# Final residual sum and layernorm: third term moved into the PSUM accumulation, with statistics and scaling read from PSUM

A Trainium2 kernel in raw Bass, reviewed for correctness before it was run.

## The reference

~~~python
import numpy as np
import jax
import jax.numpy as jnp
def _softmax(x, axis=-1):
    return jax.nn.softmax(x, axis=axis)
def _gelu(x):
    return jax.nn.gelu(x, approximate=True)
def _silu(x):
    return jax.nn.silu(x)
def _sigmoid(x):
    return jax.nn.sigmoid(x)
def _layernorm(x, axis=-1, eps=1e-05):
    m = jnp.mean(x, axis=axis, keepdims=True)
    v = jnp.var(x, axis=axis, keepdims=True)
    return (x - m) / jnp.sqrt(v + eps)
def _scatter_add(tgt, idx, src, axis=0):
    return tgt.at[idx].add(src)
def _segment_sum(src, seg, n):
    return jax.ops.segment_sum(src, seg, n)
kernel_name = 'mk_seq_postln_d1_jaxref_r8_c46488'
def setup_inputs(seed: int=0):
    np.random.seed(seed)
    _w = jnp.asarray
    def _L0_attn_setup():
        import jax, jax.numpy as jnp
        import numpy as np
        B, L, D_MODEL, D_STATE, D_HIDDEN = (4, 512, 128, 32, 512)
        RMIN, RMAX, MAX_PHASE = (0.8, 0.95, 2.0 * np.pi)
        def _lru_scan(lam, Bu):
            lam_b = jnp.broadcast_to(lam, Bu.shape)
            def comb(a, b):
                return (a[0] * b[0], b[0] * a[1] + b[1])
            _, states = jax.lax.associative_scan(comb, (lam_b, Bu), axis=1)
            return states
        def _reference_tuple_inner(x3d, nu_log, theta_log, B_re, B_im, C_re, C_im, D_mat, W1, W2, res_logit):
            lam = jnp.exp(-jnp.exp(nu_log) + 1j * jnp.exp(theta_log))
            gamma = jnp.sqrt(1.0 - jnp.abs(lam) ** 2)
            Bn = gamma[:, None] * (B_re + 1j * B_im)
            Bu = jnp.einsum('bld,nd->bln', x3d.astype(jnp.complex64), Bn)
            states = _lru_scan(lam.astype(jnp.complex64), Bu)
            y = jnp.einsum('bln,mn->blm', states, C_re + 1j * C_im).real + jnp.einsum('bld,md->blm', x3d, D_mat)
            z = jax.nn.gelu(y @ W1) @ W2
            out = x3d + jax.nn.sigmoid(res_logit) * z
            st = states[:, -1]
            return (out, st)
        key = jax.random.key(seed)
        ks = jax.random.split(key, 10)
        u1 = jax.random.uniform(ks[0], (D_STATE,))
        u2 = jax.random.uniform(ks[1], (D_STATE,))
        nu_log = jnp.log(-0.5 * jnp.log(u1 * (RMAX ** 2 - RMIN ** 2) + RMIN ** 2))
        theta_log = jnp.log(MAX_PHASE * u2)
        B_re = jax.random.normal(ks[2], (D_STATE, D_MODEL)) / np.sqrt(2.0 * D_MODEL)
        B_im = jax.random.normal(ks[3], (D_STATE, D_MODEL)) / np.sqrt(2.0 * D_MODEL)
        C_re = jax.random.normal(ks[4], (D_MODEL, D_STATE)) / np.sqrt(D_STATE)
        C_im = jax.random.normal(ks[5], (D_MODEL, D_STATE)) / np.sqrt(D_STATE)
        D_mat = jax.random.normal(ks[6], (D_MODEL, D_MODEL)) / np.sqrt(D_MODEL)
        W1 = jax.random.normal(ks[7], (D_MODEL, D_HIDDEN)) * np.sqrt(2.0 / D_MODEL)
        W2 = jax.random.normal(ks[8], (D_HIDDEN, D_MODEL)) * np.sqrt(2.0 / D_HIDDEN)
        res_logit = jnp.asarray(-1.0, dtype=jnp.float32)
        x3d = jax.random.normal(ks[9], (B, L, D_MODEL), dtype=jnp.float32)
        return {'x3d': x3d, 'nu_log': nu_log, 'theta_log': theta_log, 'B_re': B_re, 'B_im': B_im, 'C_re': C_re, 'C_im': C_im, 'D_mat': D_mat, 'W1': W1, 'W2': W2, 'res_logit': res_logit}
    _L0_attn_in = _L0_attn_setup()
    def _L0_ffn_setup():
        import jax, jax.numpy as jnp
        import numpy as np
        TOP_K = 2
        key = jax.random.key(seed)
        ks = jax.random.split(key, 6)
        B, S, D, E, H = (4, 256, 128, 8, 512)
        x = jax.random.normal(ks[0], (B, S, D), dtype=jnp.float32)
        Wg = jax.random.normal(ks[1], (D, E), dtype=jnp.float32) * 0.02
        W1 = jax.random.normal(ks[2], (E, D, H), dtype=jnp.float32) * 0.02
        b1 = jnp.zeros((E, H), dtype=jnp.float32)
        W2 = jax.random.normal(ks[3], (E, H, D), dtype=jnp.float32) * 0.02
        b2 = jnp.zeros((E, D), dtype=jnp.float32)
        return {'x': x, 'Wg': Wg, 'W1': W1, 'b1': b1, 'W2': W2, 'b2': b2}
    _L0_ffn_in = _L0_ffn_setup()
    _d = {'L0_attn_x3d': _L0_attn_in['x3d'], 'L0_attn_nu_log': _L0_attn_in['nu_log'], 'L0_attn_theta_log': _L0_attn_in['theta_log'], 'L0_attn_B_re': _L0_attn_in['B_re'], 'L0_attn_B_im': _L0_attn_in['B_im'], 'L0_attn_C_re': _L0_attn_in['C_re'], 'L0_attn_C_im': _L0_attn_in['C_im'], 'L0_attn_D_mat': _L0_attn_in['D_mat'], 'L0_attn_W1': _L0_attn_in['W1'], 'L0_attn_W2': _L0_attn_in['W2'], 'L0_attn_res_logit': _L0_attn_in['res_logit'], 'L0_ffn_Wg': _L0_ffn_in['Wg'], 'L0_ffn_W1': _L0_ffn_in['W1'], 'L0_ffn_b1': _L0_ffn_in['b1'], 'L0_ffn_W2': _L0_ffn_in['W2'], 'L0_ffn_b2': _L0_ffn_in['b2']}
    _x0 = _d['L0_attn_x3d']
    _d['L0_attn_x3d'] = jax.random.normal(jax.random.fold_in(jax.random.key(seed), 1), (16, 256, 128), dtype=_x0.dtype)
    del _x0
    return _d
def reference(L0_attn_x3d, L0_attn_nu_log, L0_attn_theta_log, L0_attn_B_re, L0_attn_B_im, L0_attn_C_re, L0_attn_C_im, L0_attn_D_mat, L0_attn_W1, L0_attn_W2, L0_attn_res_logit, L0_ffn_Wg, L0_ffn_W1, L0_ffn_b1, L0_ffn_W2, L0_ffn_b2):
    def _L0_attn_ref(x3d, nu_log, theta_log, B_re, B_im, C_re, C_im, D_mat, W1, W2, res_logit):
        import jax, jax.numpy as jnp
        import numpy as np
        B, L, D_MODEL, D_STATE, D_HIDDEN = (4, 512, 128, 32, 512)
        RMIN, RMAX, MAX_PHASE = (0.8, 0.95, 2.0 * np.pi)
        def _lru_scan(lam, Bu):
            lam_b = jnp.broadcast_to(lam, Bu.shape)
            def comb(a, b):
                return (a[0] * b[0], b[0] * a[1] + b[1])
            _, states = jax.lax.associative_scan(comb, (lam_b, Bu), axis=1)
            return states
        def _reference_tuple_inner(x3d, nu_log, theta_log, B_re, B_im, C_re, C_im, D_mat, W1, W2, res_logit):
            lam = jnp.exp(-jnp.exp(nu_log) + 1j * jnp.exp(theta_log))
            gamma = jnp.sqrt(1.0 - jnp.abs(lam) ** 2)
            Bn = gamma[:, None] * (B_re + 1j * B_im)
            Bu = jnp.einsum('bld,nd->bln', x3d.astype(jnp.complex64), Bn)
            states = _lru_scan(lam.astype(jnp.complex64), Bu)
            y = jnp.einsum('bln,mn->blm', states, C_re + 1j * C_im).real + jnp.einsum('bld,md->blm', x3d, D_mat)
            z = jax.nn.gelu(y @ W1) @ W2
            out = x3d + jax.nn.sigmoid(res_logit) * z
            st = states[:, -1]
            return (out, st)
        return _reference_tuple_inner(x3d, nu_log, theta_log, B_re, B_im, C_re, C_im, D_mat, W1, W2, res_logit)[0]
    def _L0_ffn_ref(x, Wg, W1, b1, W2, b2):
        import jax, jax.numpy as jnp
        import numpy as np
        TOP_K = 2
        B, S, D = x.shape
        E = Wg.shape[1]
        xf = x.reshape(-1, D)
        T = xf.shape[0]
        logits = xf @ Wg
        probs = jax.nn.softmax(logits, axis=-1)
        weights, indices = jax.lax.top_k(probs, TOP_K)
        cw = jnp.zeros((T, E), dtype=x.dtype).at[jnp.arange(T)[:, None], indices].set(weights)
        out = jnp.zeros_like(xf)
        for e in range(E):
            h = jax.nn.gelu(xf @ W1[e] + b1[e], approximate=False)
            y = h @ W2[e] + b2[e]
            out = out + y * cw[:, e:e + 1]
        return out.reshape(B, S, D)
    x = L0_attn_x3d
    x = _layernorm(x + _L0_attn_ref(x, L0_attn_nu_log, L0_attn_theta_log, L0_attn_B_re, L0_attn_B_im, L0_attn_C_re, L0_attn_C_im, L0_attn_D_mat, L0_attn_W1, L0_attn_W2, L0_attn_res_logit), axis=-1)
    x = _layernorm(x + _L0_ffn_ref(x, L0_ffn_Wg, L0_ffn_W1, L0_ffn_b1, L0_ffn_W2, L0_ffn_b2), axis=-1)
    return x
_drawn_inputs = setup_inputs
def setup_inputs(seed=0):
    import zlib
    import numpy as np
    out = dict(_drawn_inputs(seed))
    spreads = {'L0_ffn_b1': (0.0, 0.8), 'L0_ffn_b2': (0.0, 0.36)}
    factors = {'L0_ffn_W1': 4.673, 'L0_ffn_W2': 4.239}
    for name, (base, spread) in spreads.items():
        noise = np.random.default_rng([zlib.crc32(name.encode()), seed]).standard_normal(out[name].shape)
        drawn = base * np.exp(spread * noise) if base else spread * noise
        out[name] = jnp.asarray(drawn.astype(out[name].dtype))
    for name, factor in factors.items():
        out[name] = (out[name] * factor).astype(out[name].dtype)
    return out
~~~

## The kernel before

This version passed the check below.

Parts that the change does not touch are left out, as marked.

~~~python
from contextlib import ExitStack
import concourse.bass as bass
from concourse import mybir
P = 128
F32 = mybir.dt.float32
F32R = mybir.dt.float32r
U32 = mybir.dt.uint32
I32 = mybir.dt.int32
ALU = mybir.AluOpType
ACT = mybir.ActivationFunctionType
AX_X = mybir.AxisListType.X
D = 128
NS = 32
H = 512
HB = H // P
E = 8
CHUNK = 512
QT = CHUNK // P
ROW = D + 2
EPS = 1e-5
ROUND = 1.5 * 2.0**23
ROUND15 = 1.5 * 2.0**8
TWO_PI = 6.283185
BIG = 3.0e38
PARTS = (3, 5)
SQ = 3
SLOTS = SQ * P
ROUTE1 = 1
PIECES = (0, 6, 10, 13, 16)
PADS = 6
FB = 4
YO = 21
# ... lines 33 to 36 left out
def build(nc, x, nu_log, theta_log, B_re, B_im, C_re, C_im, D_mat, W1, W2, res_logit,
          Wg, FW1, fb1, FW2, fb2, out):
    NSEQ, S, _ = x.shape
    T = NSEQ * S
    NCH = T // CHUNK
    NT = T // P
# ... lines 43 to 47 left out
    MT = sum(slots)
    MMAX = max(slots)
    NTP = max(tiles)
# ... lines 51 to 54 left out
    with ctx:
        def sb(name, shape, dt=F32):
            return ctx.enter_context(nc.sbuf_tensor(name, shape, dt))
        def sem(name):
            return ctx.enter_context(nc.semaphore(name))
        slots_d = nc.dram_tensor("slots_d", [MT * SLOTS, ROW], F32, kind="Internal").ap()
        results_d = nc.dram_tensor("results_d", [2 * T + MT * SLOTS, D], F32, kind="Internal").ap()
        bank = [ctx.enter_context(nc.psum_tensor(f"bank{i}", [P, 512], F32)) for i in range(8)]
        XT_PS, BU_PS, Y_PS, Z_PS, R_PS, LG_PS = bank[0], bank[1], bank[2], bank[5], bank[6], bank[7]
        H_PS = [bank[3], bank[4]]
        XTB_PS, ZB_PS, YB_PS = bank[0], [bank[1], bank[2]], [bank[5], bank[6]]
        ident = sb("ident", [P, P])
        ones = sb("ones", [P, P])
        before = sb("before", [P, P])
# ... lines 69 to 85 left out
        turn = sb("turn", [P, 4])
        late = sb("late", [P, 4 * CHUNK])
        early = sb("early", [P, max(4 * P + 2 * NS + S, 2 * NTP * (2 * E + 1) + MMAX * E)])
        steps = early[:, 4 * P + 2 * NS:4 * P + 2 * NS + S]
        ph, ph2 = (late[:, n * CHUNK:(n + 1) * CHUNK].rearrange("p (a s) -> p a s", a=2) for n in range(2))
        cs = sb("cs", [P, 2, S])
        tin = sb("tin", [P, S])
# ... lines 93 to 103 left out
        wgc = sb("wgc", [P, E])
        fst = late[:, 2 * CHUNK:4 * CHUNK].rearrange("p (a h) -> p a h", a=2)
        fw = sb("fw", [P, E, 4 * H], F32R)
        fbias = sb("fbias", [P, E, HB + 1])
        buse = sb("buse", [P, 2, HB + 1])
        work = sb("work", [P, max(YO * SLOTS, 11 * CHUNK)])
        pt, ut, qc, qs = (work[:, n * CHUNK:(n + 1) * CHUNK] for n in range(4))
        xr = work[:, 4 * CHUNK:6 * CHUNK].rearrange("p (k q d) -> p k q d", k=2, q=QT)
        xt32 = work[:, 6 * CHUNK:9 * CHUNK].rearrange("p (k n) -> p k n", k=3)
        aw_st = work[:, 9 * CHUNK:11 * CHUNK].rearrange("p (a h) -> p a h", a=2)
        yo = work[:, 0:YO * SLOTS].rearrange("p (m q d) -> p m q d", m=YO, q=SQ)
        xt_h, xt_l = sb("xt_h", [P, 2, CHUNK], F32R), sb("xt_l", [P, 2, CHUNK], F32R)
        y_h, y_l = sb("y_h", [P, CHUNK], F32R), sb("y_l", [P, CHUNK], F32R)
        h32 = sb("h32", [P, 2, CHUNK])
        h_h, h_l = sb("h_h", [P, HB, CHUNK], F32R), sb("h_l", [P, HB, CHUNK], F32R)
        rt = sb("rt", [P, CHUNK])
        st6 = sb("st6", [P, QT, 6])
        mv = sb("mv", [P, QT, 2])
# ... lines 122 to 130 left out
        n = NTP * E
        oh = late[:, 0:2 * n].rearrange("p (k t e) -> p k t e", k=2, e=E)
        lg2, dst = (late[:, i * n:(i + 1) * n].rearrange("p (t e) -> p t e", e=E) for i in (2, 3))
        hits, incl = (late[:, i * n:(i + 1) * n] for i in (4, 5))
        eq, sc = (early[:, i * n:(i + 1) * n].rearrange("p (t e) -> p t e", e=E) for i in range(2))
        dk = sb("dk", [P, 2, NTP])
        slot_i = sb("slot_i", [P, 2, NT], U32)
        xin, xex = (early[:, 2 * n + i * NTP * (E + 1):2 * n + (i + 1) * NTP * (E + 1)] for i in range(2))
        den = sb("den", [P, NTP])
        rden = sb("rden", [P, NTP])
        cnt = sb("cnt", [P, 8, E])
        at = 2 * n + 2 * NTP * (E + 1)
        cmp = early[:, at:at + MMAX * E].rearrange("p (m e) -> p m e", e=E)
        ej = sb("ej", [P, MMAX])
        expert = sb("expert", [P, MT + 2])
        pair = sb("pair", [P, MT])
        experts = sb("experts", [P, MT], I32)
        ht_h = [h_h[:, b, 0:SLOTS] for b in range(HB)]
        ht_l = [h_l[:, b, 0:SLOTS] for b in range(HB)]
        xb = late[:, 4 * CHUNK - 2 * SQ * ROW:].rearrange("p (k q r) -> p k q r", k=2, q=SQ)
        xbt_h = [xt_h[:, k, 0:SLOTS] for k in range(2)]
        xbt_l = [xt_l[:, k, 0:SLOTS] for k in range(2)]
        yt = rt
        wslot = sb("wslot", [P, MT * SQ])
        dest = sb("dest", [P, MT * SQ], U32)
        sent = rows[:, 1].rearrange("p t r -> p (t r)")
        def y01(c):
            place, at = (sent, c) if c < PARTS[0] else (work, c - PARTS[0])
            return place[:, 2 * at * CHUNK:2 * (at + 1) * CHUNK].rearrange("p (a n) -> p a n", a=2)
        r3 = late[:, 0:FB * CHUNK].rearrange("p (k q d) -> p k q d", k=FB, q=QT)
        res = fw[:, :, :].rearrange("p e h -> p (e h)")[:, 0:NCH * CHUNK].bitcast(F32).rearrange("p (c q d) -> p c q d", c=NCH, q=QT)
        FQ = FB * QT
        f_st6 = early[:, 0:6 * FQ].rearrange("p (k q n) -> p k q n", k=FB, q=QT)
        f_mv = early[:, 6 * FQ:8 * FQ].rearrange("p (k q n) -> p k q n", k=FB, q=QT)
        f_var, f_nmean, f_rstd, f_nmr = (early[:, n * FQ:(n + 1) * FQ].rearrange("p (k q) -> p k q", k=FB) for n in range(8, 12))
        SUM_PS = [bank[i] for i in (1, 2, 0, 3, 4, 7)]
        names = """zero_ready const_ready par_loaded b_loaded aw_loaded
            exps_ready negnu_ready decay_ready om_ready gam_ready dve_link pool_link ones_ready sig_exp cs_ready
            tables_ready cc_ready setup_t setup_sb w_ready wgm_ready wgc_ready fw_hi fw_lo
            xT_ready xt_sb x_lo bu_ready p_ready u_ready q_ready y_ready y_hi y_lo
            pre_a h_act hh_ready hl_ready z_ready r_ready st_ready mv_ready ve_ready rstd_ready nmr_ready
            rt_ready row0_ready row1_ready lg_ready lg_sb
            hits_ready rank_ready rank_sb xin_ready xex_ready routed route_ready
            dispatched0 dispatched1 prefilled bias_loaded biasT_ready fbias_ready
            xTb_ready meta_ready w1use_ready w2use_ready xb_hi xb_lo preb_ready gelu_b hbh_ready hbh1_ready hbl_ready
            zb_ready yt_ready yT_ready yo_ready
            f_sum f_r f_st f_mv f_ve f_rstd f_nmr f_res f_res_last""".split()
        sm = {n: sem(n) for n in names}
        xr_loaded = [sem(f"xr_loaded{i}") for i in range(2)]
        fst_loaded = [sem(f"fst_loaded{i}") for i in range(2)]
        xb_loaded = [sem(f"xb_loaded{i}") for i in range(2)]
        kept = MT - YO
        GROUP = kept // 3
        assert kept % 3 == 0 and slots[0] <= kept
        returned = [sem(f"returned{i}") for i in range(4)]
        y0_loaded = [sem(f"y0_loaded{i}") for i in range(NCH)]
        y1_loaded = [sem(f"y1_loaded{i}") for i in range(NCH)]
        stored = sem("stored")
        NFW = 2 * E
        def pieces(c):
            return range(*PIECES[c:c + 2]) if c + 1 < len(PIECES) else range(0)
        def fw_src(n):
            return FW1[n] if n < E else FW2[n - E].rearrange("(c p) d -> p c d", p=P)
        def fw_stage(n):
            return fst[:, n % 2, :]
        def fw_stage_in(n):
            return fst[:, n % 2, :] if n < E else fst[:, n % 2, :].rearrange("p (c d) -> p c d", c=HB)
        def fw_dst(n, part):
            place = 2 * (n // E) + part
            return fw[:, n % E, place * H:(place + 1) * H]
        def wait_loaded(eng, g, k):
            eng.wait_ge(xb_loaded[k], 8 * (g - k) + 16)
        block = ctx.enter_context(nc.Block())
        @block.sync
        def _(sp):
            def over_states(src):
                return bass.AP(tensor=src.tensor, offset=0, ap=[[0, 4], [1, NS], [1, 1]])
            sp.dma_start(logs[:, 0:1], over_states(theta_log)).then_inc(sm["par_loaded"], 16)
            sp.dma_start(logs[:, 1:2], over_states(nu_log)).then_inc(sm["par_loaded"], 16)
            sp.dma_start(logs[:, 2:3], bass.AP(tensor=res_logit.tensor, offset=0, ap=[[0, P], [1, 1]])).then_inc(sm["par_loaded"], 16)
            for k in range(4):
                sp.dma_start(ball[k * NS:(k + 1) * NS, :], B_re if k in (0, 3) else B_im).then_inc(sm["b_loaded"], 16)
            sp.dma_start(xr[:, 0], x_t[0]).then_inc(xr_loaded[0], 16)
            sp.dma_start(cre[:], C_re).then_inc(sm["b_loaded"], 16)
# ... lines 215 to 256 left out
                    for k in range(2):
                        load(2 * i + (a + k), (a + k) % 2)
            sp.wait_ge(sm["dispatched0"], 16 * 2 * tiles[0])
            load(0, 0)
            load(1, 1)
            loads(2, slot0[1])
            sp.wait_ge(sm["dispatched1"], 16 * 2 * tiles[1])
            loads(slot0[1], MT)
            def results(c):
                src = results_d[0:2 * T, :].rearrange("(a c q p) d -> c a p q d", a=2, q=QT, p=P)[c]
                for a in range(2):
                    sp.dma_start(y01(c)[:, a].rearrange("p (q d) -> p q d", q=QT), src[a]).then_inc((y0_loaded, y1_loaded)[a][c], 16)
            for i in range(3):
                sp.wait_ge(returned[i], 16 * SQ * GROUP)
            for c in range(PARTS[0]):
                results(c)
            sp.wait_ge(returned[3], 16 * SQ * YO)
            for c in range(PARTS[0], NCH):
                results(c)
            for c in range(NCH):
                sp.wait_ge(sm["f_res"], c + 1)
                if c == NCH - 1:
                    sp.wait_ge(sm["f_res_last"], 1)
                sp.dma_start(out_t[c], res[:, c]).then_inc(stored, 16)
            sp.wait_ge(stored, 16 * NCH)
            sp.wait_ge(sm["prefilled"], 16 * PADS)
        @block.gpsimd
        def _(pool):
            pool.memset(ident[:], 0.0).then_inc(sm["pool_link"], 1)
            pool.memset(base_e[:], 2.718281828459045)
            pool.memset(minus[:], -1.0)
            pool.memset(halves[:], 0.5)
            pool.memset(mhalves[:], -0.5).then_inc(sm["pool_link"], 1)
            pool.iota(steps[:], [[1, S]], base=0, channel_multiplier=0, allow_small_or_imprecise_dtypes=True).then_inc(sm["const_ready"], 1)
            pool.wait_ge(sm["par_loaded"], 16 * 3)
            pool.wait_ge(sm["pool_link"], 2)
            pool.tensor_tensor(exps[:, 0:2], base_e[:, 0:2], logs[:, 0:2], ALU.pow).then_inc(sm["exps_ready"], 1)
            pool.wait_ge(sm["exps_ready"], 1)
            pool.tensor_tensor(negnu[:], exps[:, 1:2], minus[:, 0:1], ALU.mult).then_inc(sm["negnu_ready"], 1)
            pool.wait_ge(sm["negnu_ready"], 1)
            pool.tensor_tensor(decay[:], base_e[:, 0:1], negnu[:], ALU.pow).then_inc(sm["decay_ready"], 1)
            pool.affine_select(out=ident[:], in_=ident[:], compare_op=ALU.not_equal, fill=1.0, base=0,
                               pattern=[[-1, P]], channel_multiplier=1).then_inc(sm["const_ready"], 1)
            pool.wait_ge(sm["om_ready"], 1)
# ... lines 301 to 311 left out
            pool.affine_select(out=before[:], in_=ones[:], compare_op=ALU.is_gt, fill=0.0, base=0,
                               pattern=[[1, P]], channel_multiplier=-1).then_inc(sm["const_ready"], 1)
            pool.iota(rev[:], [[-1, E]], base=E, channel_multiplier=0, allow_small_or_imprecise_dtypes=True)
            pool.iota(tok[:], [[P, NT]], base=0, channel_multiplier=1, allow_small_or_imprecise_dtypes=True)
            pool.iota(dump[:], [[P, MT * SQ]], base=2 * T, channel_multiplier=1, allow_small_or_imprecise_dtypes=True)
            pool.iota(jio[:], [[1, MMAX]], base=0, channel_multiplier=0, allow_small_or_imprecise_dtypes=True)
            pool.memset(restart[:, :].rearrange("p (e t) -> p e t", e=E)[:, :, 0:1], 0.0).then_inc(sm["const_ready"], 1)
            def weights(n):
# ... lines 320 to 343 left out
            for c in range(NCH + 2):
                if c > routed:
                    if c == routed + 1:
                        pool.wait_ge(sm["prefilled"], 16 * PADS)
                        pool.wait_ge(sm["routed"], 1)
                        pool.wait_ge(sm["row1_ready"], PARTS[0])
                    last = min(4 * (c - routed) - 2, tiles[0])
                    for i in range(first, last):
                        dispatch(0, i)
                    first = last
                if c >= 2:
                    norm(c - 2)
# ... lines 356 to 363 left out
            def final_norm(c, k):
                pool.wait_ge(sm["f_mv"], QT * c + QT)
                wait(pool, sm["f_res"], c + 1 - FB)
                pool.tensor_tensor(f_var[:, k], f_mv[:, k, :, 1], epss[:, 4:8], ALU.add).then_inc(sm["f_ve"], 1)
                pool.tensor_tensor(f_nmean[:, k], f_mv[:, k, :, 0], minus[:], ALU.mult)
                pool.wait_ge(sm["f_ve"], c + 1)
                pool.tensor_tensor(f_rstd[:, k], f_var[:, k], mhalves[:], ALU.pow).then_inc(sm["f_rstd"], 1)
                pool.wait_ge(sm["f_rstd"], c + 1)
                pool.tensor_tensor(f_nmr[:, k], f_nmean[:, k], f_rstd[:, k], ALU.mult).then_inc(sm["f_nmr"], 1)
            for c in range(NCH):
                final_norm(c, c % FB)
        @block.scalar
        def _(act):
# ... lines 377 to 382 left out
            def rows_of(c):
                act.wait_ge(sm["nmr_ready"], c + 1)
                for q in range(QT):
                    i = QT * c + q
                    last = act.activation(rows[:, 0, i, 0:D], R_PS[:, q * D:(q + 1) * D], ACT.Identity, bias=nmr[:, q:q + 1], scale=rstd[:, i:i + 1])
                last.then_inc(sm["row0_ready"], 1)
                act.wait_ge(sm["row0_ready"], c + 1)
                act.copy(rows[:, 1, QT * c:QT * (c + 1), 0:D], rows[:, 0, QT * c:QT * (c + 1), 0:D]).then_inc(sm["row1_ready"], 1)
# ... lines 391 to 421 left out
            for a, b, src, sign in ((0, 0, cre, 1.0), (0, 1, cim, -1.0), (1, 0, cim, -1.0), (1, 1, cre, -1.0)):
                places = cc[:, a, :].rearrange("p (r b n) -> p r b n", r=2, b=2)[:, :, b, :]
                act.activation(places, src[:, :].rearrange("p (a n) -> p a n", a=1).to_broadcast([P, 2, NS]),
                               ACT.Copy, scale=sign).then_inc(sm["cc_ready"], 1)
            x_copy(0)
            act.wait_ge(sm["tables_ready"], 1)
            act.activation(cs[:, :, :].rearrange("p a s -> p (a s)"), ph[:, :, :].rearrange("p a s -> p (a s)"),
                           ACT.Sin, scale=TWO_PI).then_inc(sm["cs_ready"], 1)
            x_copy(1)
            act.preload_act_table_set("gelu_apprx_tanh_and_others")
# ... lines 432 to 435 left out
            def evacuate(g, k):
                act.wait_ge(sm["zb_ready"], HB * (g + 1))
                wait(act, sm["yT_ready"], g)
                act.activation(yt[:, 0:SLOTS], ZB_PS[k][:, 0:SLOTS], ACT.Identity,
                               bias=buse[:, k, HB:HB + 1]).then_inc(sm["yt_ready"], 1)
            def step(g, k, now, prev, nxt, far, nth):
                if prev and not now:
                    evacuate(g - 1, 1 - k)
                if now:
                    act.wait_ge(sm["w2use_ready"], g + 1)
                    for b in range(HB):
                        act.wait_ge(sm["preb_ready"], HB * g + (b + 1))
                        wait(act, sm["hbl_ready"], HB * g + (b - 1))
                        act.activation(h32[:, b % 2, 0:SLOTS], H_PS[b % 2][:, 0:SLOTS], ACT.Gelu,
                                       bias=buse[:, k, b:b + 1]).then_inc(sm["gelu_b"], 1)
                        if b % 2 == 0:
                            act.wait_ge(sm["gelu_b"], HB * g + (b + 1))
# ... lines 453 to 458 left out
                if prev:
                    act.wait_ge(sm["yT_ready"], g)
                    act.wait_ge(sm["meta_ready"], g)
                    for q in range(SQ):
                        i = (g - 1) * SQ + q
                        w = wslot[:, i:i + 1] if isinstance(i, int) else wslot[:, bass.ds(i, 1)]
                        last = act.activation(row_of_yo(g - 1, q), YB_PS[1 - k][:, q * D:(q + 1) * D], ACT.Copy, scale=w)
                    last.then_inc(sm["yo_ready"], 1)
            def row_of_yo(g, q):
                if isinstance(g, int):
                    return yo[:, g % YO, q, :]
                return yo[:, bass.ds(g % YO, 1), q, :].rearrange("p a d -> p (a d)")
            def second_exp():
                softmax_exp(1)
                act.preload_act_table_set("gelu_and_others")
            x_high(0, 0)
            rows_of(NCH - 2)
            def sent_back(i):
                return lambda: act.wait_ge(returned[i], 16 * SQ * GROUP)
            walk(act, MT, step, {ROUTE1: lambda: act.wait_ge(sm["rt_ready"], NCH),
                                 ROUTE1 + 1: lambda: rows_of(NCH - 1), ROUTE1 + 3: second_exp,
                                 **{YO + 1 + GROUP * i: sent_back(i) for i in range(3)}})
            def final_apply(c, k):
                act.wait_ge(sm["f_nmr"], c + 1)
                for q in range(QT if c < NCH - 1 else QT // 2):
                    last = act.activation(res[:, c, q, :], r3[:, k, q, :], ACT.Identity, bias=f_nmr[:, k, q:q + 1], scale=f_rstd[:, k, q:q + 1])
                last.then_inc(sm["f_res"], 1)
            for c in range(NCH):
                final_apply(c, c % FB)
        @block.vector
        def _(dve):
            chain = [0]
            def link(ins):
                chain[0] += 1
                ins.then_inc(sm["dve_link"], 1)
                dve.wait_ge(sm["dve_link"], chain[0])
            dve.wait_ge(sm["exps_ready"], 1)
            link(dve.tensor_scalar(turn[:, 0:1], exps[:, 0:1], 0.15915494309189535, None, ALU.mult))
            link(dve.tensor_scalar(turn[:, 1:2], turn[:, 0:1], ROUND, -ROUND, ALU.add, ALU.add))
            link(dve.tensor_tensor(turn[:, 0:1], turn[:, 0:1], turn[:, 1:2], ALU.subtract))
            link(dve.tensor_scalar(turn[:, 2:3], turn[:, 0:1], ROUND15, -ROUND15, ALU.add, ALU.add))
            link(dve.tensor_tensor(turn[:, 3:4], turn[:, 0:1], turn[:, 2:3], ALU.subtract))
            dve.wait_ge(sm["decay_ready"], 1)
            link(dve.tensor_tensor(om[:], decay[:], decay[:], ALU.mult))
            dve.tensor_scalar(om[:], om[:], -1.0, 1.0, ALU.mult, ALU.add).then_inc(sm["om_ready"], 1)
            dve.wait_ge(sm["const_ready"], 1)
            link(dve.tensor_scalar(ph[:, 0, :], steps[:], turn[:, 2:3], None, ALU.mult))
# ... lines 506 to 528 left out
            def both(t):
                return t.rearrange("p (a s) -> p a s", a=1).to_broadcast([P, 2, S])
            def two(t):
                return t.rearrange("p (a s) -> p a s", a=2)
            def turn_in(c):
                dve.wait_ge(sm["bu_ready"], c + 1)
# ... lines 535 to 544 left out
            def stats(c):
                dve.wait_ge(sm["rt_ready"], c + 1)
                for q in range(QT):
                    dve.bn_stats(st6[:, q, :], R_PS[:, q * D:(q + 1) * D]).then_inc(sm["st_ready"], 1)
            def aggregate(c):
                dve.wait_ge(sm["st_ready"], QT * (c + 1))
# ... lines 551 to 596 left out
            def over_e(t, n):
                return t.rearrange("p (n a) -> p n a", a=1).to_broadcast([P, n, E])
            def route_choice(p, k):
                n, t0 = tiles[p], tile0[p]
                lgp = lg[:, t0:t0 + n, :]
                if k == 0:
                    dve.wait_ge(sm["lg_sb"], starts[p] + PARTS[p])
                    src = lgp
                else:
                    src = lg2[:, 0:n, :]
                    link(dve.scalar_tensor_tensor(out=src, in0=oh[:, 0, 0:n, :], scalar=-BIG, in1=lgp, op0=ALU.mult, op1=ALU.add))
# ... lines 608 to 640 left out
            def route_slots(p):
# ... lines 642 to 650 left out
                for k in range(2):
                    ins = dve.scalar_tensor_tensor(out=s12[:, k, 0:n], in0=dk[:, k, 0:n], scalar=-1.0, in1=tok[:, t0:t0 + n], op0=ALU.mult, op1=ALU.add)
                link(ins)
                for k in range(2):
                    dve.tensor_scalar(rows[:, k, t0:t0 + n, D], s12[:, k, 0:n], float(k * T - 2 * T - off), None, ALU.add)
# ... lines 656 to 690 left out
            def experts_of(g):
                at = experts[0:1, g:g + 1] if isinstance(g, int) else experts[0:1, bass.ds(g, 1)]
                e = dve.value_load(at, min_val=0, max_val=E * E * E - 1)
                return [e // (E * E), (e // E) % E, e % E]
            def part_of_weights(k, e, a):
                return dve.tensor_copy(wuse[k][:, 2 * a:2 * a + 2, :].rearrange("p a h -> p (a h)"),
                                       fw[:, bass.ds(e, 1), 2 * a * H:2 * (a + 1) * H].rearrange("p a h -> p (a h)"))
            def weights1(g, k, e):
# ... lines 699 to 705 left out
            def meta(g, k):
                i = SQ * g
                cut = (lambda t: t[:, i:i + SQ]) if isinstance(g, int) else (lambda t: t[:, bass.ds(i, SQ)])
                wait_loaded(dve, g, k)
                dve.tensor_tensor(cut(dest), xb[:, k, :, D], cut(dump), ALU.add)
# ... lines 711 to 715 left out
            def step(g, k, now, prev, nxt, far, nth):
                if now:
                    for b in range(HB):
                        if b % 2:
# ... lines 720 to 722 left out
                            dve.wait_ge(sm["hbh1_ready"], 2 * g + (b // 2 + 1))
                        else:
                            dve.wait_ge(sm["hbh_ready"], 2 * g + (b // 2 + 1))
                        dve.tensor_tensor(ht_l[b], h32[:, b % 2, 0:SLOTS], ht_h[b].bitcast(F32), ALU.subtract).then_inc(sm["hbl_ready"], 1)
                        if b == 0 and nxt and nth != 1:
                            held[:] = experts_of(g + 1)
                        e = held[1:] if nth == 1 else held
                        if b == 1 and nxt:
                            x_low(g + 1, 1 - k)
# ... lines 732 to 741 left out
                    weights1(0, 0, e[0])
                    weights2(0, 0, e[0])
            logits(NCH - 1)
            route_choice(1, 0)
            x_low(0, 0)
            weights1(1, 1, e[1])
            meta(0, 0)
            route_choice(1, 1)
            def last_stats():
                stats(NCH - 1)
                aggregate(NCH - 1)
                route_hits(1)
            def second_ranks():
                route_exponents(1)
                route_ranks(1)
            def second_weights():
                route_weights(1)
                route_experts(1)
                dve.wait_ge(sm["route_ready"], 2)
            walk(dve, MT, step, {ROUTE1: last_stats, ROUTE1 + 1: second_ranks,
                                 ROUTE1 + 2: lambda: route_slots(1), ROUTE1 + 3: second_weights})
            def final_sum(c, k):
                wait(dve, sm["f_res"], c + 1 - FB)
                dve.wait_ge(sm["f_sum"], c + 1)
                dve.wait_ge(y1_loaded[c], 16)
                dve.tensor_tensor(r3[:, k].rearrange("p q d -> p (q d)"), SUM_PS[c % len(SUM_PS)][:], y01(c)[:, 1], ALU.add).then_inc(sm["f_r"], 1)
            def final_stats(c, k):
                dve.wait_ge(sm["f_r"], c + 1)
                for q in range(QT):
                    dve.bn_stats(f_st6[:, k, q, :], r3[:, k, q, :]).then_inc(sm["f_st"], 1)
            def final_aggregate(c, k):
                wait(dve, sm["f_nmr"], c + 1 - FB)
                dve.wait_ge(sm["f_st"], QT * c + QT)
                for q in range(QT):
                    dve.bn_aggr(f_mv[:, k, q, :], f_st6[:, k, q, :]).then_inc(sm["f_mv"], 1)
            late_from = PARTS[0] + 1
            for c in range(NCH):
                final_sum(c, c % FB)
                if c > late_from:
                    final_aggregate(c - 1, (c - 1) % FB)
                final_stats(c, c % FB)
                if c < late_from or c == NCH - 1:
                    final_aggregate(c, c % FB)
            c, k = NCH - 1, (NCH - 1) % FB
            dve.wait_ge(sm["f_nmr"], NCH)
            for q in range(QT // 2, QT):
                ins = dve.tensor_scalar(res[:, c, q, :], r3[:, k, q, :], f_rstd[:, k, q:q + 1], f_nmr[:, k, q:q + 1], ALU.mult, ALU.add)
            ins.then_inc(sm["f_res_last"], 1)
        @block.tensor
        def _(pe):
            mm = pe.matmul
            pe.wait_ge(sm["const_ready"], 2)
            def x_transposed(c):
                pe.wait_ge(xr_loaded[c % 2], 16 * (c // 2 + 1))
                wait(pe, sm["xt_sb"], c)
                for q in range(QT):
                    last = pe.transpose(XT_PS[:, q * P:(q + 1) * P], xr[:, c % 2, q, :], ident[:])
                last.then_inc(sm["xT_ready"], 1)
            x_transposed(0)
            pe.wait_ge(sm["b_loaded"], 16 * 7)
            pe.wait_ge(sm["cc_ready"], 4)
            pe.transpose(Z_PS[:, 0:P], ball[:], ident[:])
            pe.transpose(Z_PS[:, P:2 * P], dm[:], ident[:])
            pe.transpose(Z_PS[:, 2 * P:3 * P], cc[:, 0, :], ident[:])
            pe.transpose(Z_PS[:, 3 * P:4 * P], cc[:, 1, :], ident[:]).then_inc(sm["setup_t"], 1)
            def products(out_, wh, wl, xh, xl, start, stop):
                mm(out_, wh, xh, start=start, stop=False)
                mm(out_, wh, xl, start=False, stop=False)
                return mm(out_, wl, xh, start=False, stop=stop)
            def inputs(c):
                pe.wait_ge(sm["x_lo"], c + 1)
                wait(pe, sm["p_ready"], c)
                products(BU_PS[:], bt_h[:], bt_l[:], xt_h[:, c % 2, :], xt_l[:, c % 2, :], True, True).then_inc(sm["bu_ready"], 1)
            def logits(c):
                pe.wait_ge(sm["r_ready"], c + 1)
# ... lines 817 to 819 left out
                for q in range(QT):
                    last = mm(LG_PS[:, q * E:(q + 1) * E], rt[:, q * P:(q + 1) * P], wgc[:], start=True, stop=True)
                last.then_inc(sm["lg_ready"], 1)
            def r_transposed(c):
                wait(pe, sm["row0_ready"], c)
                for q in range(QT):
                    last = pe.transpose(R_PS[:, q * D:(q + 1) * D], rt[:, q * P:(q + 1) * P], ident[:])
                last.then_inc(sm["rt_ready"], 1)
            def outputs(c):
                wait(pe, sm["y_lo"], c)
                pe.wait_ge(sm["q_ready"], 2 * c + 2)
                mm(Y_PS[:], wcs[:, 0, :], qc, start=True, stop=False)
                mm(Y_PS[:], wcs[:, 1, :], qs, start=False, stop=False)
                products(Y_PS[:], dt_h[:], dt_l[:], xt_h[:, c % 2, :], xt_l[:, c % 2, :], False, True).then_inc(sm["y_ready"], 1)
            def chunk(c):
                pe.wait_ge(sm["y_lo"], c + 1)
                for b in range(HB):
                    wait(pe, sm["h_act"], HB * c + b - 1)
                    products(H_PS[b % 2][:], w1_h[:, b * P:(b + 1) * P], w1_l[:, b * P:(b + 1) * P], y_h[:], y_l[:],
                             True, True).then_inc(sm["pre_a"], 1)
                    if b == 1:
                        if c + 2 < NCH:
# ... lines 842 to 858 left out
            def ranks(p):
                pe.wait_ge(sm["const_ready"], 4)
                pe.wait_ge(sm["hits_ready"], p + 1)
                mm(LG_PS[:, 0:E], before[:], cnt[:, 0, :], start=True, stop=True)
                mm(LG_PS[:, E:2 * E], ones[:], cnt[:, 0, :], start=True, stop=True).then_inc(sm["rank_ready"], 1)
            x_transposed(1)
            pe.wait_ge(sm["setup_sb"], 1)
            inputs(0)
            pe.wait_ge(sm["ones_ready"], 1)
            pe.wait_ge(sm["bias_loaded"], 48)
            mm(LG_PS[:, 0:E], ones[:], wg[:], start=True, stop=True).then_inc(sm["wgm_ready"], 1)
            for b in range(HB + 1):
                last = pe.transpose(H_PS[0][:, b * E:(b + 1) * E], bst[:, b * P:(b + 1) * P], ident[0:E, 0:E])
            last.then_inc(sm["biasT_ready"], 1)
            outputs(0)
            inputs(1)
# ... lines 875 to 877 left out
            def xt(g, k):
                wait_loaded(pe, g, k)
                wait(pe, sm["xb_lo"], g)
                for q in range(SQ):
                    last = pe.transpose(XTB_PS[:, q * P:(q + 1) * P], xb[:, k, q, 0:D], ident[:])
                last.then_inc(sm["xTb_ready"], 1)
            def hidden(g, k, b):
                wait(pe, sm["gelu_b"], HB * g + (b - 1))
                products(H_PS[b % 2][:, 0:SLOTS], wuse[k][:, 0, b * P:(b + 1) * P], wuse[k][:, 1, b * P:(b + 1) * P],
                         xbt_h[k], xbt_l[k], True, True).then_inc(sm["preb_ready"], 1)
            def step(g, k, now, prev, nxt, far, nth):
                if now:
                    hidden(g, k, 2)
                    hidden(g, k, 3)
                if prev:
                    pe.wait_ge(sm["yt_ready"], g)
                    wait(pe, sm["yo_ready"], g - 2)
                    for q in range(SQ):
                        last = pe.transpose(YB_PS[1 - k][:, q * D:(q + 1) * D], yt[:, q * P:(q + 1) * P], ident[:])
                    last.then_inc(sm["yT_ready"], 1)
                if now:
                    pe.wait_ge(sm["w2use_ready"], g + 1)
# ... lines 900 to 904 left out
                            hidden(g + 1, 1 - k, 1)
                        if b == 3 and far:
                            xt(g + 2, k)
                        pe.wait_ge(sm["hbl_ready"], HB * g + (b + 1))
                        products(ZB_PS[k][:, 0:SLOTS], wuse[k][:, 2, b * D:(b + 1) * D], wuse[k][:, 3, b * D:(b + 1) * D],
                                 ht_h[b], ht_l[b], b == 0, b == HB - 1).then_inc(sm["zb_ready"], 1)
            for c in range(NCH):
                chunk(c)
            logits(NCH - 1)
            xt(0, 0)
            pe.wait_ge(sm["w1use_ready"], 1)
            pe.wait_ge(sm["xb_lo"], 1)
            hidden(0, 0, 0)
            hidden(0, 0, 1)
            xt(1, 1)
            r_transposed(NCH - 1)
            def after_last_rows():
                pe.wait_ge(sm["row0_ready"], NCH)
                ranks(1)
            walk(pe, MT, step, {ROUTE1 + 1: after_last_rows})
            def x1_sum(c):
                wait(pe, sm["f_r"], c + 1 - len(SUM_PS))
                out_ = SUM_PS[c % len(SUM_PS)][:, :].rearrange("p (q d) -> p q d", q=QT)
                mm(out_, ident[:], rows[:, 0, QT * c:QT * (c + 1), 0:D], start=True, stop=False)
            x1_before = {0: [0], 1: [1], 2: [2], 3: [3, 4, 5], 4: [6, 7]}
            for c in range(NCH):
                for n in x1_before.get(c, []):
                    x1_sum(n)
                pe.wait_ge(y0_loaded[c], 16)
                mm(SUM_PS[c % len(SUM_PS)][:], ident[:], y01(c)[:, 0], start=False, stop=True).then_inc(sm["f_sum"], 1)
def walk(eng, M, step, cuts):
    def one(g):
        if g in cuts:
            cuts[g]()
        step(g, g % 2, g < M, g >= 1, g + 1 < M, g + 2 < M, None)
    first = ROUTE1 + 3
    at = sorted({first, *(g for g in cuts if g > first), M - 2})
    for g in range(first):
        one(g)
    for a, b in zip(at, at[1:]):
        if a in cuts:
            cuts[a]()
        if b - a >= 2:
            with eng.Fori(0, (b - a) // 2) as i:
                for k in range(2):
                    step(2 * i + (a + k), (a + k) % 2, True, True, True, True, k)
        if (b - a) % 2:
            step(b - 1, (b - 1) % 2, True, True, True, True, None)
    one(M - 2)
    one(M - 1)
    one(M)
_INS = ["L0_attn_x3d", "L0_attn_nu_log", "L0_attn_theta_log", "L0_attn_B_re", "L0_attn_B_im", "L0_attn_C_re",
        "L0_attn_C_im", "L0_attn_D_mat", "L0_attn_W1", "L0_attn_W2", "L0_attn_res_logit",
        "L0_ffn_Wg", "L0_ffn_W1", "L0_ffn_b1", "L0_ffn_W2", "L0_ffn_b2"]
_OUTS = [((16, 256, 128), "float32")]
def kernel(**inputs):
# ... lines 961 to 963 left out
    from concourse.bass_utils import run_bass_kernel_spmd as _run
    nc = _bacc.Bacc("TRN2", target_bir_lowering=False, num_devices=1)
    arrays, args = {}, []
    for name in _INS:
# ... lines 968 to 970 left out
        args.append(nc.dram_tensor(f"in_{name}_dram", a.shape, _mybir.dt.from_np(a.dtype), kind="ExternalInput").ap())
    for i, (shape, dtype) in enumerate(_OUTS):
        dt = _mybir.dt.from_np(_np.dtype(dtype))
        args.append(nc.dram_tensor(f"out_{i}_dram", shape, dt, kind="ExternalOutput").ap())
    build(nc, *args)
    r = _run(nc, [arrays], core_ids=[0])
    return r.results[0]["out_0_dram"]
~~~

## The change

The last stage adds x1 and the two expert results per token, then normalises the rows. The change lets TensorE accumulate all three terms in one PSUM bank per chunk through identity matmuls. VectorE then takes `bn_stats` from that bank and ScalarE applies scale and bias from it, so the SBUF copy `r3` and the VectorE add disappear. ScalarE also takes over the whole last chunk, which removes the split finish and the semaphore `f_res_last`.

~~~diff
--- before.py
+++ after.py
@@ -156,15 +156,16 @@
         sent = rows[:, 1].rearrange("p t r -> p (t r)")
         def y01(c):
             place, at = (sent, c) if c < PARTS[0] else (work, c - PARTS[0])
             return place[:, 2 * at * CHUNK:2 * (at + 1) * CHUNK].rearrange("p (a n) -> p a n", a=2)
-        r3 = late[:, 0:FB * CHUNK].rearrange("p (k q d) -> p k q d", k=FB, q=QT)
         res = fw[:, :, :].rearrange("p e h -> p (e h)")[:, 0:NCH * CHUNK].bitcast(F32).rearrange("p (c q d) -> p c q d", c=NCH, q=QT)
         FQ = FB * QT
         f_st6 = early[:, 0:6 * FQ].rearrange("p (k q n) -> p k q n", k=FB, q=QT)
         f_mv = early[:, 6 * FQ:8 * FQ].rearrange("p (k q n) -> p k q n", k=FB, q=QT)
         f_var, f_nmean, f_rstd, f_nmr = (early[:, n * FQ:(n + 1) * FQ].rearrange("p (k q) -> p k q", k=FB) for n in range(8, 12))
         SUM_PS = [bank[i] for i in (1, 2, 0, 3, 4, 7)]
+        def sum_of(c, q):
+            return SUM_PS[c % len(SUM_PS)][:, q * D:(q + 1) * D]
         names = """zero_ready const_ready par_loaded b_loaded aw_loaded
             exps_ready negnu_ready decay_ready om_ready gam_ready dve_link pool_link ones_ready sig_exp cs_ready
             tables_ready cc_ready setup_t setup_sb w_ready wgm_ready wgc_ready fw_hi fw_lo
             xT_ready xt_sb x_lo bu_ready p_ready u_ready q_ready y_ready y_hi y_lo
@@ -173,9 +174,9 @@
             hits_ready rank_ready rank_sb xin_ready xex_ready routed route_ready
             dispatched0 dispatched1 prefilled bias_loaded biasT_ready fbias_ready
             xTb_ready meta_ready w1use_ready w2use_ready xb_hi xb_lo preb_ready gelu_b hbh_ready hbh1_ready hbl_ready
             zb_ready yt_ready yT_ready yo_ready
-            f_sum f_r f_st f_mv f_ve f_rstd f_nmr f_res f_res_last""".split()
+            f_sum f_st f_mv f_ve f_rstd f_nmr f_res""".split()
         sm = {n: sem(n) for n in names}
         xr_loaded = [sem(f"xr_loaded{i}") for i in range(2)]
         fst_loaded = [sem(f"fst_loaded{i}") for i in range(2)]
         xb_loaded = [sem(f"xb_loaded{i}") for i in range(2)]
@@ -274,10 +275,8 @@
             for c in range(PARTS[0], NCH):
                 results(c)
             for c in range(NCH):
                 sp.wait_ge(sm["f_res"], c + 1)
-                if c == NCH - 1:
-                    sp.wait_ge(sm["f_res_last"], 1)
                 sp.dma_start(out_t[c], res[:, c]).then_inc(stored, 16)
             sp.wait_ge(stored, 16 * NCH)
             sp.wait_ge(sm["prefilled"], 16 * PADS)
         @block.gpsimd
@@ -479,10 +478,10 @@
                                  ROUTE1 + 1: lambda: rows_of(NCH - 1), ROUTE1 + 3: second_exp,
                                  **{YO + 1 + GROUP * i: sent_back(i) for i in range(3)}})
             def final_apply(c, k):
                 act.wait_ge(sm["f_nmr"], c + 1)
-                for q in range(QT if c < NCH - 1 else QT // 2):
-                    last = act.activation(res[:, c, q, :], r3[:, k, q, :], ACT.Identity, bias=f_nmr[:, k, q:q + 1], scale=f_rstd[:, k, q:q + 1])
+                for q in range(QT):
+                    last = act.activation(res[:, c, q, :], sum_of(c, q), ACT.Identity, bias=f_nmr[:, k, q:q + 1], scale=f_rstd[:, k, q:q + 1])
                 last.then_inc(sm["f_res"], 1)
             for c in range(NCH):
                 final_apply(c, c % FB)
         @block.vector
@@ -759,35 +758,25 @@
                 route_experts(1)
                 dve.wait_ge(sm["route_ready"], 2)
             walk(dve, MT, step, {ROUTE1: last_stats, ROUTE1 + 1: second_ranks,
                                  ROUTE1 + 2: lambda: route_slots(1), ROUTE1 + 3: second_weights})
-            def final_sum(c, k):
-                wait(dve, sm["f_res"], c + 1 - FB)
+            def final_stats(c, k):
+                wait(dve, sm["f_nmr"], c + 1 - FB)
                 dve.wait_ge(sm["f_sum"], c + 1)
-                dve.wait_ge(y1_loaded[c], 16)
-                dve.tensor_tensor(r3[:, k].rearrange("p q d -> p (q d)"), SUM_PS[c % len(SUM_PS)][:], y01(c)[:, 1], ALU.add).then_inc(sm["f_r"], 1)
-            def final_stats(c, k):
-                dve.wait_ge(sm["f_r"], c + 1)
                 for q in range(QT):
-                    dve.bn_stats(f_st6[:, k, q, :], r3[:, k, q, :]).then_inc(sm["f_st"], 1)
+                    dve.bn_stats(f_st6[:, k, q, :], sum_of(c, q)).then_inc(sm["f_st"], 1)
             def final_aggregate(c, k):
                 wait(dve, sm["f_nmr"], c + 1 - FB)
                 dve.wait_ge(sm["f_st"], QT * c + QT)
                 for q in range(QT):
                     dve.bn_aggr(f_mv[:, k, q, :], f_st6[:, k, q, :]).then_inc(sm["f_mv"], 1)
             late_from = PARTS[0] + 1
             for c in range(NCH):
-                final_sum(c, c % FB)
+                final_stats(c, c % FB)
                 if c > late_from:
                     final_aggregate(c - 1, (c - 1) % FB)
-                final_stats(c, c % FB)
                 if c < late_from or c == NCH - 1:
                     final_aggregate(c, c % FB)
-            c, k = NCH - 1, (NCH - 1) % FB
-            dve.wait_ge(sm["f_nmr"], NCH)
-            for q in range(QT // 2, QT):
-                ins = dve.tensor_scalar(res[:, c, q, :], r3[:, k, q, :], f_rstd[:, k, q:q + 1], f_nmr[:, k, q:q + 1], ALU.mult, ALU.add)
-            ins.then_inc(sm["f_res_last"], 1)
         @block.tensor
         def _(pe):
             mm = pe.matmul
             pe.wait_ge(sm["const_ready"], 2)
@@ -922,17 +911,19 @@
                 pe.wait_ge(sm["row0_ready"], NCH)
                 ranks(1)
             walk(pe, MT, step, {ROUTE1 + 1: after_last_rows})
             def x1_sum(c):
-                wait(pe, sm["f_r"], c + 1 - len(SUM_PS))
+                wait(pe, sm["f_res"], c + 1 - len(SUM_PS))
                 out_ = SUM_PS[c % len(SUM_PS)][:, :].rearrange("p (q d) -> p q d", q=QT)
                 mm(out_, ident[:], rows[:, 0, QT * c:QT * (c + 1), 0:D], start=True, stop=False)
             x1_before = {0: [0], 1: [1], 2: [2], 3: [3, 4, 5], 4: [6, 7]}
             for c in range(NCH):
                 for n in x1_before.get(c, []):
                     x1_sum(n)
                 pe.wait_ge(y0_loaded[c], 16)
-                mm(SUM_PS[c % len(SUM_PS)][:], ident[:], y01(c)[:, 0], start=False, stop=True).then_inc(sm["f_sum"], 1)
+                mm(SUM_PS[c % len(SUM_PS)][:], ident[:], y01(c)[:, 0], start=False, stop=False)
+                pe.wait_ge(y1_loaded[c], 16)
+                mm(SUM_PS[c % len(SUM_PS)][:], ident[:], y01(c)[:, 1], start=False, stop=True).then_inc(sm["f_sum"], 1)
 def walk(eng, M, step, cuts):
     def one(g):
         if g in cuts:
             cuts[g]()
~~~

## The check

The check is the build for the chip, then a run in the instruction-level simulator with its race detector on. The run must end, and the outputs must be finite and agree with the reference within bounds. The ways it can end:

A. it passes
B. a data race: two accesses to the same memory (SBUF, PSUM or DRAM) that nothing orders, a PSUM bank conflict among them
C. a semaphore race: a wait that different increments can meet, or an increment or clear that is not ordered with a wait and can change what the wait sees
D. deadlock or hang: instructions wait on each other for ever, whether the build finds the cycle, the simulator stops, or the run times out
E. NaN or inf turns up in an output or on the way
F. wrong values: finite, but they differ from the reference by more than the check allows
G. a read of memory that was never written or still holds another tile's data, or an access out of bounds
H. the build refuses the kernel: no space, an operand or instruction that the hardware rules do not allow, or a check of the builder such as low-precision accumulation
I. the chip stops the program with an error

## The review, before the run

Numbers used: T = 4096, NCH = 8, QT = 4, FB = 4, six banks in `SUM_PS`, PARTS = (3, 5), `late_from` = 4.

**Reuse of the sum banks (most at risk).** A bank now lives until ScalarE has applied the norm, not just until a VectorE add.
- Only chunks 6 and 7 reuse banks: `bank[1]` from chunk 0 and `bank[2]` from chunk 1.
- `wait(pe, sm["f_res"], c + 1 - len(SUM_PS))` asks for f_res >= 1 and >= 2. `f_res` rises on the fourth activation of each chunk, so ScalarE's reads are over.
- The `bn_stats` reads of that chunk come earlier on the chain f_st, f_mv, f_nmr, f_res, so VectorE's reads are ordered too.
- The first layernorm uses the same pattern: `r_transposed` waits only on `row0_ready` although VectorE also read `R_PS`.

**Bank conflicts.** ScalarE reads chunk c only after `f_nmr` reaches c+1, which follows all four `bn_stats` of c. VectorE may then be on c+1 and later, in other banks. Chunk c+6 cannot be written, and so cannot be read, before f_res >= c+1. `f_sum` sits on the third matmul, so no reader meets an open group.

**Accumulation.** `x1_sum` starts with `start=True` over all 512 columns, and both y matmuls use `start=False`. Chunks 3, 4 and 5 are open together but in banks 3, 4 and 7, so no start clears another group's written bits (the Trainium skill's page "PSUM — Partial Sum Buffer" makes that clear bank-wide). Banks 5 and 6 are not used.

**Deadlock.** PE stops at c = 4 for f_res >= 2.
- That needs aggregates 0 and 1, which VectorE issues in its own trips 0 and 1 from f_sum 1 and 2, already posted.
- VectorE issues stats 4 with no aggregate, then stats 5 and aggregate 4, stats 6 and aggregate 5, stats 7 and aggregates 6 and 7. All eight are covered, and f_mv ends at 32.
- stats 7 waits for f_nmr >= 4, which needs f_mv 16 from trip 3. Pool's chunk 7 waits for f_res >= 4, which needs only f_nmr 4. There is no cycle.

**Small slots.** `f_st6` slot k is rewritten by stats c after f_nmr >= c-3, which implies that the aggregate of c-4 finished. `f_mv` keeps its f_nmr wait. `f_rstd` and `f_nmr` keep Pool's f_res wait, and ScalarE is now their only reader outside Pool.

**Swapped order in VectorE.** stats c now precedes aggregate c-1. The wait f_st >= 4c for the older chunk is met by increments of one in-order engine, and the slots differ modulo 4.

**y1 path.** The wait on `y1_loaded[c]` moved from VectorE to PE, directly before the matmul that reads `y01(c)[:, 1]`. That operand is a contiguous fp32 [128, 512] slice like y0. `results(c)` loads both halves fully, so the identity's zeros multiply only finite, written data.

**Output.** `res` aliases `fw`. ScalarE writes it after f_nmr, hence after VectorE's last weight copies. ScalarE now writes all four q of chunk 7, so SP's `f_res` wait alone covers the store.

**Names.** Every visible use of `r3`, `f_r` and `f_res_last` is gone. A use in an omitted line would stop the build, but nothing shown suggests one.

**Numerics.** The order stays (x1 + y0) + y1 in fp32. x1 and y0 already passed through fp32 identity matmuls. `bn_stats` from PSUM and `ACT.Identity` from PSUM are both already used on `R_PS`.

**First use of each bank.** The waits of the expert walk (`yt_ready`, `hbl_ready`, `xb_lo`) that freed these banks are untouched.

The place that deserves the least trust is the transitive release of banks 1 and 2 by `f_res`. It holds on the chain above.

Chances: A 92%, B 3%, C 1%, D 1%, E 0.5%, F 1%, G 0.5%, H 0.8%, I 0.2%.

Forecast: A

## The result

The version passed the check. It also gave the right result on a Trainium2 chip.

## An earlier try

An earlier version of this change failed with a data race:

~~~text
PsumBankConflict: PSUM bank conflict (core 0): Activation READ(bank2) and the earlier DVE READ(bank2) both use PSUM bank 2, partitions 0-31, and nothing orders them: the earlier instruction is DVE instruction #778 and engine Activation is only synchronized with DVE instructions through #776. Two engines may not access one 2048-byte PSUM bank within the same 32-partition quadrant at the same time, reads included and whether or not their bytes overlap (here partitions 0-127 on DVE and 0-127 on Activation): the bank is one single-ported RAM per partition and the hardware does not arbitrate. On trn2 the NEFF runs to completion and NRT reports TRAINIUM_NC_ERROR_TYPE_PSUM_COLLISION (NRT_EXEC_COMPLETED_WITH_ERR, code 1004), a colliding read can return corrupted data and a colliding Activation or DVE write is mostly dropped; measured for every pairing of a PE write, an Activation read or write and a DVE read or write in one block, clean across quadrants and across banks. Order the two with a semaphore wait, or put them on different banks. (neuron-cc's scheduler fences such pairs, in a pass concourse does not run; Tile serializes the accesses to each PSUM bank.)
[cut]
~~~

From that version to this one:

~~~diff
--- before.py
+++ after.py
@@ -169,19 +169,19 @@
             exps_ready negnu_ready decay_ready om_ready gam_ready dve_link pool_link ones_ready sig_exp cs_ready
             tables_ready cc_ready setup_t setup_sb w_ready wgm_ready wgc_ready fw_hi fw_lo
             xT_ready xt_sb x_lo bu_ready p_ready u_ready q_ready y_ready y_hi y_lo
             pre_a h_act hh_ready hl_ready z_ready r_ready st_ready mv_ready ve_ready rstd_ready nmr_ready
             rt_ready row0_ready row1_ready lg_ready lg_sb
             hits_ready rank_ready rank_sb xin_ready xex_ready routed route_ready
             dispatched0 dispatched1 prefilled bias_loaded biasT_ready fbias_ready
             xTb_ready meta_ready w1use_ready w2use_ready xb_hi xb_lo preb_ready gelu_b hbh_ready hbh1_ready hbl_ready
             zb_ready yt_ready yT_ready yo_ready
-            f_sum f_st f_mv f_ve f_rstd f_nmr f_res f_res_last""".split()
+            f_sum f_st f_mv f_ve f_rstd f_nmr f_res""".split()
         sm = {n: sem(n) for n in names}
         xr_loaded = [sem(f"xr_loaded{i}") for i in range(2)]
         fst_loaded = [sem(f"fst_loaded{i}") for i in range(2)]
         xb_loaded = [sem(f"xb_loaded{i}") for i in range(2)]
         kept = MT - YO
         GROUP = kept // 3
         assert kept % 3 == 0 and slots[0] <= kept
         returned = [sem(f"returned{i}") for i in range(4)]
         y0_loaded = [sem(f"y0_loaded{i}") for i in range(NCH)]
@@ -270,20 +270,18 @@
             for i in range(3):
                 sp.wait_ge(returned[i], 16 * SQ * GROUP)
             for c in range(PARTS[0]):
                 results(c)
             sp.wait_ge(returned[3], 16 * SQ * YO)
             for c in range(PARTS[0], NCH):
                 results(c)
             for c in range(NCH):
                 sp.wait_ge(sm["f_res"], c + 1)
-                if c == NCH - 1:
-                    sp.wait_ge(sm["f_res_last"], 1)
                 sp.dma_start(out_t[c], res[:, c]).then_inc(stored, 16)
             sp.wait_ge(stored, 16 * NCH)
             sp.wait_ge(sm["prefilled"], 16 * PADS)
         @block.gpsimd
         def _(pool):
             pool.memset(ident[:], 0.0).then_inc(sm["pool_link"], 1)
             pool.memset(base_e[:], 2.718281828459045)
             pool.memset(minus[:], -1.0)
             pool.memset(halves[:], 0.5)
@@ -475,19 +473,19 @@
             x_high(0, 0)
             rows_of(NCH - 2)
             def sent_back(i):
                 return lambda: act.wait_ge(returned[i], 16 * SQ * GROUP)
             walk(act, MT, step, {ROUTE1: lambda: act.wait_ge(sm["rt_ready"], NCH),
                                  ROUTE1 + 1: lambda: rows_of(NCH - 1), ROUTE1 + 3: second_exp,
                                  **{YO + 1 + GROUP * i: sent_back(i) for i in range(3)}})
             def final_apply(c, k):
                 act.wait_ge(sm["f_nmr"], c + 1)
-                for q in range(QT if c < NCH - 1 else QT // 2):
+                for q in range(QT):
                     last = act.activation(res[:, c, q, :], sum_of(c, q), ACT.Identity, bias=f_nmr[:, k, q:q + 1], scale=f_rstd[:, k, q:q + 1])
                 last.then_inc(sm["f_res"], 1)
             for c in range(NCH):
                 final_apply(c, c % FB)
         @block.vector
         def _(dve):
             chain = [0]
             def link(ins):
                 chain[0] += 1
@@ -772,23 +770,18 @@
                 for q in range(QT):
                     dve.bn_aggr(f_mv[:, k, q, :], f_st6[:, k, q, :]).then_inc(sm["f_mv"], 1)
             late_from = PARTS[0] + 1
             for c in range(NCH):
                 final_stats(c, c % FB)
                 if c > late_from:
                     final_aggregate(c - 1, (c - 1) % FB)
                 if c < late_from or c == NCH - 1:
                     final_aggregate(c, c % FB)
-            c, k = NCH - 1, (NCH - 1) % FB
-            dve.wait_ge(sm["f_nmr"], NCH)
-            for q in range(QT // 2, QT):
-                ins = dve.tensor_scalar(res[:, c, q, :], sum_of(c, q), f_rstd[:, k, q:q + 1], f_nmr[:, k, q:q + 1], ALU.mult, ALU.add)
-            ins.then_inc(sm["f_res_last"], 1)
         @block.tensor
         def _(pe):
             mm = pe.matmul
             pe.wait_ge(sm["const_ready"], 2)
             def x_transposed(c):
                 pe.wait_ge(xr_loaded[c % 2], 16 * (c // 2 + 1))
                 wait(pe, sm["xt_sb"], c)
                 for q in range(QT):
                     last = pe.transpose(XT_PS[:, q * P:(q + 1) * P], xr[:, c % 2, q, :], ident[:])
~~~

## Why

The riskiest place is a bank that VectorE and ScalarE both read. Chunk c uses `SUM_PS[c % len(SUM_PS)]`. With eight chunks and six banks, `bank[1]` serves chunks 0 and 6, and `bank[2]` serves chunks 1 and 7. Two things must hold.

Within one chunk, the statistics must finish before ScalarE reads. VectorE waits with `dve.wait_ge(sm["f_st"], QT * c + QT)` before its `bn_aggr` instructions. Pool waits for their `f_mv` increments and ends in `f_nmr`. ScalarE starts with `act.wait_ge(sm["f_nmr"], c + 1)`. All four `bn_stats` of the chunk therefore precede the first activation.

After that point, VectorE must not read the bank again until ScalarE has finished with the chunk. In this version it does not: behind the loop over `final_stats` and `final_aggregate` there is no further read of chunk 7.

The earlier try decides this point. It kept the split finish: ScalarE took two quarters of the last chunk and VectorE took the other two with `dve.tensor_scalar(res[:, c, q, :], sum_of(c, q), ...)`. Each side waited only until the norm of chunk 7 was ready, so nothing ordered them. Chunk 7 lies in `SUM_PS[1]`, which is `bank[2]`, and the tool named an Activation read and a DVE read of bank2. Different columns did not help, because the rule covers a bank and 32-partition quadrant whether or not bytes overlap.

The same split had passed while its source was `r3` in SBUF. Only the source's memory made it illegal. Giving all four quarters to ScalarE was the whole repair, and `f_res_last` went with it.

The second place is the rewrite by TensorE. `wait(pe, sm["f_res"], c + 1 - len(SUM_PS))` asks for 1 before chunk 6 and 2 before chunk 7. `f_res` rises on the last activation of a chunk, so ScalarE has finished, and VectorE's statistics lie earlier on the same chain. A wait on `f_st` would have freed the bank while ScalarE could still be due to read it (not run).

This wait closes no cycle. TensorE reaches it at c = 4 after posting `f_sum` four times. VectorE aggregates chunks 0 to 3 in their own trips, so `f_res` can reach 2 without anything further from TensorE.

The third place is the sum. In it, `start=True` appears only on the x1 matmul, which covers the whole bank. Both y matmuls use `start=False`, and groups open together lie in different banks. The increment of `f_sum` is on the y1 matmul, behind `pe.wait_ge(y1_loaded[c], 16)`. Had it stayed on the y0 matmul, statistics could have started before y1 was added, with TensorE still due to write that bank (not run).

The evidence does not settle the slips marked as not run. The lines left out, such as the helper `wait`, are covered only by the passing result.

## On a chip

This version also gave the right result on a Trainium2 chip, which the result states. A chip run shows one timing, and a collision needs overlapping accesses; the Trainium skill's page "PSUM — Partial Sum Buffer" says such a run still finishes, with status 1004 and possibly wrong data, so the code's semaphore chain carries the ordering argument and one clean run cannot replace it.

## The review in hindsight

The forecast was right. The deciding step was the paragraph on bank conflicts: "ScalarE reads chunk c only after `f_nmr` reaches c+1, which follows all four `bn_stats` of c. VectorE may then be on c+1 and later, in other banks." With the chain for `f_res`, that covers all six banks over all eight chunks.

There is one gap in emphasis. For chunk 7 there is no later chunk, so the sentence holds only because VectorE's `tensor_scalar` tail was deleted. The review mentions that deletion under "Output", as a matter of whether "SP's `f_res` wait alone covers the store". It does not say that keeping the split with a PSUM source would have put two engines in `bank[2]` with nothing between them. The earlier try failed exactly there, while the review gave least trust to the release of banks 1 and 2 by `f_res`.

## What to carry to other kernels

When an operand moves from SBUF to PSUM, list again every engine that reads it. Two engines sharing work on separate columns of one PSUM bank, in the same 32-partition quadrant, need an order between them, reads against reads included. When a bank's last reader changes, check that the writer's reuse wait covers that reader and every other reader of the bank, and count which trips actually share a bank. Look at the code after the loop as well, since a special finish for the last trip can break a rule that the loop keeps.
